# A change to a kernel

A Trainium2 kernel in Tile for eight cores. Each change is traced through the code before it is run; then its result is given, and at the end why.

## The inputs

From the reference program:

~~~python
kernel_name = 'mk_xattn_ffn_d1_seqx_r4_3b9cda'
~~~

The reference program's inputs, by name, type and shape, before any split over the cores:

~~~text
x: bfloat16 [8, 256, 512]
ctx_2048: bfloat16 [8, 256, 512]
mask_Bx1x2048_fk1: bfloat16 [8, 1, 512]
L0_xattn_Wq: bfloat16 [256, 256]
L0_xattn_bq: bfloat16 [256]
L0_xattn_Wk: bfloat16 [256, 256]
L0_xattn_bk: bfloat16 [256]
L0_xattn_Wv: bfloat16 [256, 256]
L0_xattn_bv: bfloat16 [256]
L0_ffn_router_w: bfloat16 [8, 512]
L0_ffn_shared_gate: bfloat16 [352, 512]
L0_ffn_shared_up: bfloat16 [352, 512]
L0_ffn_shared_down: bfloat16 [512, 352]
L0_ffn_w_gate: bfloat16 [8, 352, 512]
L0_ffn_w_up: bfloat16 [8, 352, 512]
L0_ffn_w_down: bfloat16 [8, 512, 352]
~~~

## The kernel

This version passes the check below.

~~~python
import concourse.bass as bass
import concourse.tile as tile
from concourse import mybir
from concourse.kernels.custom_comms.mesh import tile_mesh_allgather_device
AF = mybir.ActivationFunctionType
ALU = mybir.AluOpType
AX = mybir.AxisListType
F32 = mybir.dt.float32
BF = mybir.dt.bfloat16
P = 128
C = 256
T = 512
H = 16
D = 16
E = 8
I = 352
CH = (0, 128, 224)
BIG = 4.0e6
CAP = 64
def input_shard_spec():
    ax = ("core_a", "core_b", "hbm")
    return {
        "x": (ax, None, None),
        "ctx_2048": (ax, None, None),
        "mask_Bx1x2048_fk1": (ax, None, None),
    }
def kernel(tc, ins, outs):
    nc = tc.nc
    x = ins["x"][0]
    ctx = ins["ctx_2048"][0]
    mask = ins["mask_Bx1x2048_fk1"][0]
    out = outs[0]
    from contextlib import ExitStack
    with ExitStack() as st:
        cst = st.enter_context(tc.sbuf_pool(name="cst", bufs=1))
        wp = st.enter_context(tc.sbuf_pool(name="wp", bufs=1))
        act = st.enter_context(tc.sbuf_pool(name="act", bufs=1))
        wk = st.enter_context(tc.sbuf_pool(name="wk", bufs=2))
        x_sb = act.tile([P, 2, T], BF, name="x_sb")
        c_sb = act.tile([P, 2, T], BF, name="c_sb")
        mT = cst.tile([P, 4], BF, name="mT")
        mTf = cst.tile([P, 4], F32, name="mTf")
        bqk = cst.tile([P, 2, 4], F32, name="bqk")
        bqkh = cst.tile([P, 2, 4], BF, name="bqkh")
        bvr = cst.tile([1, C], BF, name="bvr")
        ones = cst.tile([1, P], BF, name="ones")
        rw_sb = cst.tile([E, T], BF, name="rw_sb")
        wT = {n: wp.tile([P, 2, C], BF, name="wT" + n) for n in "kqv"}
        for k in range(2):
            nc.scalar.dma_start(out=x_sb[:, k, :], in_=x[k * P:(k + 1) * P, :])
        nc.scalar.dma_start(out=c_sb[:], in_=ctx.rearrange("(k p) t -> p k t", p=P))
        for n in "kqv":
            nc.sync.dma_start_transpose(out=wT[n][:], in_=ins["L0_xattn_W" + n][:, :])
        nc.vector.memset(bqkh[:], 0.0)
        nc.vector.memset(ones[:], 1.0)
        for n_i, n in enumerate(("L0_xattn_bk", "L0_xattn_bq")):
            src = ins[n].rearrange("(g j d) -> j d g", g=4, j=4)
            for j in range(4):
                nc.gpsimd.dma_start(out=bqkh[32 * j:32 * j + 16, n_i, :], in_=src[j])
        nc.gpsimd.dma_start(out=bvr[:], in_=ins["L0_xattn_bv"].rearrange("(o c) -> o c", o=1))
        nc.gpsimd.dma_start(out=mT[:], in_=mask.rearrange("o (k p) -> p (o k)", p=P))
        nc.gpsimd.dma_start(out=rw_sb[:], in_=ins["L0_ffn_router_w"][:, :])
        wg = [wp.tile([P, 4, 2 * I], BF, name=f"wg{p}") for p in range(4)] + [wp.tile([P, 4, I], BF, name="wg4")]
        wu = [wp.tile([P, 4, 2 * I], BF, name=f"wu{p}") for p in range(4)] + [wp.tile([P, 4, I], BF, name="wu4")]
        wd = [wp.tile([P, 3, 2 * T], BF, name=f"wd{p}") for p in range(4)] + [wp.tile([P, 3, T], BF, name="wd4")]
        def load_w(p):
            if p == 4:
                sg, su, sd = ins["L0_ffn_shared_gate"], ins["L0_ffn_shared_up"], ins["L0_ffn_shared_down"]
            else:
                sg, su = (ins[n][2 * p:2 * p + 2].rearrange("e i h -> (e i) h") for n in ("L0_ffn_w_gate", "L0_ffn_w_up"))
                sd = ins["L0_ffn_w_down"][2 * p:2 * p + 2].rearrange("e h i -> (e h) i")
            nc.sync.dma_start_transpose(out=wg[p][:], in_=sg[:, :])
            nc.sync.dma_start_transpose(out=wu[p][:], in_=su[:, :])
            nc.sync.dma_start_transpose(out=wd[p][:, 0:2, :], in_=sd[:, 0:256])
            nc.sync.dma_start_transpose(out=wd[p][:, 2:3, :], in_=sd[:, 224:352])
        for p in (4, 0, 1, 2, 3):
            load_w(p)
        ident = cst.tile([P, P], BF, name="ident")
        nc.gpsimd.memset(ident[:], 1.0)
        nc.gpsimd.affine_select(out=ident[:], in_=ident[:], pattern=[[-1, P]], base=0,
                                channel_multiplier=1, compare_op=ALU.is_equal, fill=0.0)
        ident32 = cst.tile([P, P], F32, name="ident32")
        triu = cst.tile([P, P], BF, name="triu")
        iot = cst.tile([P, E, CAP], BF, name="iot")
        nc.gpsimd.memset(ident32[:], 1.0)
        nc.gpsimd.affine_select(out=ident32[:], in_=ident32[:], pattern=[[-1, P]], base=0,
                                channel_multiplier=1, compare_op=ALU.is_equal, fill=0.0)
        nc.gpsimd.memset(triu[:], 1.0)
        nc.gpsimd.affine_select(out=triu[:], in_=triu[:], pattern=[[1, P]], base=0,
                                channel_multiplier=-1, compare_op=ALU.is_ge, fill=0.0)
        nc.gpsimd.iota(iot[:], pattern=[[0, E], [1, CAP]], base=1, channel_multiplier=0,
                       allow_small_or_imprecise_dtypes=True)
        wqp = wp.tile([P, 2, H, 32], BF, name="wqp")
        wkp = wp.tile([P, 2, H, 32], BF, name="wkp")
        nc.vector.memset(wkp[:], 0.0)
        nc.vector.memset(wqp[:], 0.0)
        nc.vector.tensor_copy(wkp[:, :, :, 0:16], wT["k"][:].rearrange("p k (h d) -> p k h d", d=D))
        nc.vector.tensor_copy(wqp[:, :, :, 0:16], wT["q"][:].rearrange("p k (h d) -> p k h d", d=D))
        qp = act.tile([P, 4, T], BF, name="qp")
        kp = act.tile([P, 4, T], BF, name="kp")
        va = act.tile([P, 4, H, 17], BF, name="va")
        qin = act.tile([P, 2, T], BF, name="qin")
        rwT = cst.tile([P, 4, E], F32, name="rwT")
        mhalf = cst.tile([P, 1], F32, name="mhalf")
        nc.gpsimd.memset(mhalf[:], -0.5)
        def layernorm(src, dst):
            s6 = wk.tile([P, 6], F32, name="s6")
            mv = wk.tile([P, 2], F32, name="mv")
            rs = wk.tile([P, 1], F32, name="rs")
            nc.vector.bn_stats(out=s6[:], in_=src)
            nc.vector.bn_aggr(out=mv[:], in_=s6[:])
            nc.vector.tensor_scalar(out=rs[:], in0=mv[:, 1:2], scalar1=1e-5, scalar2=None, op0=ALU.add)
            nc.gpsimd.tensor_tensor(out=rs[:], in0=rs[:], in1=mhalf[:], op=ALU.pow)
            nc.vector.tensor_scalar(out=dst, in0=src, scalar1=mv[:, 0:1], scalar2=rs[:], op0=ALU.subtract, op1=ALU.mult)
        for k in range(2):
            layernorm(x_sb[:, k, :], qin[:, k, :])
        nc.vector.tensor_copy(bqk[:], bqkh[:])
        nc.vector.tensor_copy(mTf[:], mT[:])
        ps_s = st.enter_context(tc.psum_pool(name="ps_s", bufs=5))
        ps_o = st.enter_context(tc.psum_pool(name="ps_o", bufs=1))
        ps_m = st.enter_context(tc.psum_pool(name="ps_m", bufs=2))
        def proj(wpad, n_i, src, dst, g):
            pt = ps_m.tile([P, T], F32, name="m")
            for k in range(2):
                nc.tensor.matmul(pt[:], lhsT=wpad[:, k, 4 * g:4 * g + 4, :].rearrange("p h d -> p (h d)"),
                                 rhs=src[:, k, :], start=(k == 0), stop=(k == 1))
            nc.vector.tensor_scalar(out=dst[:, g, :], in0=pt[:], scalar1=bqk[:, n_i, g:g + 1], scalar2=None, op0=ALU.add)
        def projk(g):
            proj(wkp, 0, c_sb, kp, g)
        def projq(g):
            proj(wqp, 1, qin, qp, g)
        def vproj(sc):
            pt = ps_m.tile([P, T], F32, name="m")
            for k in range(2):
                nc.tensor.matmul(pt[:, 0:C], lhsT=c_sb[:, k, sc * P:(sc + 1) * P], rhs=wT["v"][:, k, :],
                                 start=(k == 0), stop=False)
            nc.tensor.matmul(pt[:, 0:C], lhsT=ones[:], rhs=bvr[:], start=False, stop=True)
            nc.vector.tensor_scalar(out=va[:, sc, :, 0:16], in0=pt[:, 0:C].rearrange("p (h d) -> p h d", d=D),
                                    scalar1=mTf[:, sc:sc + 1], scalar2=None, op0=ALU.mult)
            nc.vector.tensor_copy(va[:, sc, :, 16:17], mT[:, sc:sc + 1].unsqueeze(2).to_broadcast([P, H, 1]))
        on = act.tile([P, 4, 2, P], F32, name="on")
        res = act.tile([P, 2, T], F32, name="res")
        osb = act.tile([P, 2, T], BF, name="osb")
        every = [act.tile([P, 8, T], BF, name=f"every{i}") for i in range(2)]
        pw = st.enter_context(tc.sbuf_pool(name="pw", bufs=3))
        pes, ots = {}, {}
        def scores(i):
            g, sc = divmod(i, 4)
            pe = pes[i] = pw.tile([P, 4, T], BF, name="pe")
            tiles = []
            for j in range(4):
                sps = ps_s.tile([P, T], F32, name="s")
                nc.tensor.matmul(sps[:], lhsT=kp[32 * j:32 * j + 32, g, sc * P:(sc + 1) * P],
                                 rhs=qp[32 * j:32 * j + 32, g, :], start=True, stop=True)
                nc.scalar.activation(out=pe[:, j, :], in_=sps[:], func=AF.Exp, scale=0.25)
        def av(i):
            g, sc = divmod(i, 4)
            if sc == 0:
                ots[g] = ps_o.tile([P, 4, 4, 17], F32, name="o")
            ot, pe = ots[g], pes.pop(i)
            for j in range(4):
                for t4 in range(4):
                    first = sc == 0 and j == 0 and t4 == 0
                    last = sc == 3 and j == 3 and t4 == 3
                    nc.tensor.matmul(ot[:, t4, j, :], lhsT=pe[:, j, t4 * P:(t4 + 1) * P],
                                     rhs=va[:, sc, 4 * g + j, :], start=first, stop=last, skip_group_check=True)
            if sc == 3:
                rc = wk.tile([P, 4, 4, 1], F32, name="rc")
                nc.vector.tensor_scalar(out=rc[:], in0=ot[:, :, :, 16:17], scalar1=1e-37, scalar2=None, op0=ALU.max)
                nc.vector.reciprocal(rc[:], rc[:])
                nc.vector.tensor_tensor(out=rc[:], in0=rc[:], in1=mT[:].unsqueeze(2).unsqueeze(3).to_broadcast([P, 4, 4, 1]), op=ALU.mult)
                tile_i, off = g // 2, (g % 2) * 64
                nc.vector.tensor_tensor(out=on[:, :, tile_i, off:off + 64].rearrange("p k (j d) -> p k j d", d=D),
                                        in0=ot[:, :, :, 0:16], in1=rc[:].to_broadcast([P, 4, 4, 16]), op=ALU.mult)
        KC = (P, 96, P)
        def ffn_tile(m):
            xa = ps_m.tile([P, T], F32, name="m")
            for t4 in range(4):
                nc.tensor.transpose(xa[:, t4 * P:(t4 + 1) * P], on[:, t4, m, :], ident32[:])
            yield
            x2 = wk.tile([P, T], F32, name="x2")
            nc.vector.tensor_tensor(out=x2[:], in0=xa[:], in1=x_sb[:, m, :], op=ALU.add)
            xn = wk.tile([P, T], F32, name="xn2")
            layernorm(x2[:], xn[:])
            xb = wk.tile([P, T], BF, name="xb")
            xtp = ps_m.tile([P, T], F32, name="m")
            for t4 in range(4):
                nc.tensor.transpose(xtp[:, t4 * P:(t4 + 1) * P], xn[:, t4 * P:(t4 + 1) * P], ident32[:])
            yield
            xT32 = wk.tile([P, 4, P], F32, name="xT32")
            xT = wk.tile([P, 4, P], BF, name="xT")
            nc.vector.tensor_copy(xT32[:], xtp[:].rearrange("p (k n) -> p k n", k=4))
            nc.scalar.copy(out=xT[:], in_=xtp[:].rearrange("p (k n) -> p k n", k=4))
            nc.vector.tensor_copy(xb[:], xn[:])
            lg = ps_m.tile([P, T], F32, name="m")
            for k in range(4):
                nc.tensor.matmul(lg[:, 0:E], lhsT=xT32[:, k, :], rhs=rwT[:, k, :], start=(k == 0), stop=(k == 3))
            yield
            mx = wk.tile([P, 8], F32, name="mx")
            nm = wk.tile([P, 1], F32, name="nm")
            lgs = wk.tile([P, E], F32, name="lgs")
            msk = wk.tile([P, E], BF, name="msk")
            pr = wk.tile([P, E], F32, name="pr")
            sm = wk.tile([P, 1], F32, name="sm")
            cbh = wk.tile([P, E], BF, name="cbh")
            posm = wk.tile([P, E], F32, name="posm")
            nc.vector.max(out=mx[:], in_=lg[:, 0:E])
            nc.vector.tensor_scalar(out=msk[:], in0=lg[:, 0:E], scalar1=mx[:, 1:2], scalar2=None, op0=ALU.is_ge)
            nc.vector.tensor_copy(lgs[:], lg[:, 0:E])
            pp = ps_m.tile([P, T], F32, name="m")
            nc.tensor.matmul(pp[:, 0:E], lhsT=triu[:], rhs=msk[:], start=True, stop=True)
            yield
            nc.vector.tensor_tensor(out=posm[:], in0=pp[:, 0:E], in1=msk[:], op=ALU.mult)
            oh = wk.tile([P, E, CAP], BF, name="oh")
            nc.vector.tensor_tensor(out=oh[:], in0=iot[:], in1=posm[:].unsqueeze(2).to_broadcast([P, E, CAP]), op=ALU.is_equal)
            xg = wk.tile([P, 4, E * CAP], BF, name="xg")
            for k in range(4):
                gx = ps_m.tile([P, T], F32, name="m")
                nc.tensor.matmul(gx[:], lhsT=xb[:, k * P:(k + 1) * P], rhs=oh[:].rearrange("p e c -> p (e c)"), start=True, stop=True)
                if k % 2:
                    nc.vector.tensor_copy(xg[:, k, :], gx[:])
                else:
                    nc.scalar.copy(out=xg[:, k, :], in_=gx[:])
                if k % 2:
                    yield
            gs = ps_m.tile([P, 3, P], F32, name="m")
            us = ps_m.tile([P, 3, P], F32, name="m")
            for dst, w in ((gs, wg[4]), (us, wu[4])):
                for j in range(3):
                    for k in range(4):
                        nc.tensor.matmul(dst[:, j, :], lhsT=w[:, k, CH[j]:CH[j] + P], rhs=xT[:, k, :],
                                         start=(k == 0), stop=(k == 3))
            yield
            ths = wk.tile([P, 3, P], F32, name="ths")
            nc.scalar.activation(out=ths[:], in_=gs[:], func=AF.Tanh, scale=0.5)
            hs = wk.tile([P, 3, P], BF, name="hs")
            nc.vector.scalar_tensor_tensor(out=hs[:], in0=ths[:], scalar=1.0, in1=us[:], op0=ALU.add, op1=ALU.mult)
            nc.vector.tensor_scalar(out=nm[:], in0=mx[:, 0:1], scalar1=-1.0, scalar2=None, op0=ALU.mult)
            nc.scalar.activation(out=pr[:], in_=lgs[:], func=AF.Exp, bias=nm[:], accum_out=sm[:])
            nc.vector.reciprocal(sm[:], sm[:])
            nc.vector.scalar_tensor_tensor(out=cbh[:], in0=pr[:], scalar=sm[:], in1=msk[:], op0=ALU.mult, op1=ALU.mult)
            ohc = wk.tile([P, E, CAP], BF, name="ohc")
            nc.vector.tensor_tensor(out=ohc[:], in0=oh[:], in1=cbh[:].unsqueeze(2).to_broadcast([P, E, CAP]), op=ALU.mult)
            otp = ps_m.tile([P, 4, P], BF, name="m")
            for p in range(4):
                nc.tensor.transpose(otp[:, p, :], ohc[:, 2 * p:2 * p + 2, :].rearrange("p e c -> p (e c)"), ident[:])
            yield
            ohT = wk.tile([P, 4, P], BF, name="ohT")
            nc.vector.tensor_copy(ohT[:], otp[:])
            ysb = wk.tile([P, 4, T], BF, name="ysb")
            for p in range(4):
                he = wk.tile([P, 2, 3, CAP], BF, name="he")
                for h in range(2):
                    e = 2 * p + h
                    gu = ps_m.tile([P, 2, 3, CAP], F32, name="m")
                    for w_i, w in enumerate((wg[p], wu[p])):
                        for j in range(3):
                            for k in range(4):
                                nc.tensor.matmul(gu[:, w_i, j, :], lhsT=w[:, k, h * I + CH[j]:h * I + CH[j] + P],
                                                 rhs=xg[:, k, e * CAP:(e + 1) * CAP], start=(k == 0), stop=(k == 3))
                    th = wk.tile([P, 3, CAP], F32, name="th")
                    nc.scalar.activation(out=th[:], in_=gu[:, 0], func=AF.Tanh, scale=0.5)
                    nc.vector.scalar_tensor_tensor(out=he[:, h], in0=th[:], scalar=1.0, in1=gu[:, 1], op0=ALU.add, op1=ALU.mult)
                    yield
                yp = ps_m.tile([P, T], F32, name="m")
                for j in range(3):
                    for h in range(2):
                        nc.tensor.matmul(yp[h * 64:h * 64 + 64, :], lhsT=he[0:KC[j], h, j, :],
                                         rhs=wd[p][0:KC[j], j, h * T:(h + 1) * T], start=(j == 0), stop=(j == 2))
                if p % 2:
                    nc.vector.tensor_copy(ysb[:, p, :], yp[:])
                else:
                    nc.scalar.copy(out=ysb[:, p, :], in_=yp[:])
                yield
            acc = ps_m.tile([P, T], F32, name="m")
            for j in range(3):
                nc.tensor.matmul(acc[:], lhsT=hs[0:KC[j], j, :], rhs=wd[4][0:KC[j], j, :], start=(j == 0), stop=False)
            for p in range(4):
                nc.tensor.matmul(acc[:], lhsT=ohT[:, p, :], rhs=ysb[:, p, :], start=False, stop=(p == 3))
            nc.gpsimd.tensor_tensor(out=res[:, m, :], in0=x2[:], in1=xn[:], op=ALU.add)
            nc.vector.scalar_tensor_tensor(out=osb[:, m, :], in0=acc[:], scalar=0.5, in1=res[:, m, :], op0=ALU.mult, op1=ALU.add)
        def send(m):
            tile_mesh_allgather_device(tc, every[m][:], osb[:, m, :], "R p f -> S p R f", replica_groups=[list(range(8))])
            nc.sync.dma_start(out=out[:, m * P:(m + 1) * P, :].rearrange("r p f -> p r f"), in_=every[m][:])
        def rwprep():
            rps = ps_m.tile([P, 4, E], BF, name="m")
            for k in range(4):
                nc.tensor.transpose(rps[:, k, :], rw_sb[:, k * P:(k + 1) * P], ident[0:E, 0:E])
            nc.vector.tensor_copy(rwT[:], rps[:])
        def step(gen, n=1):
            for _ in range(n):
                if next(gen, StopIteration) is StopIteration:
                    return False
            return True
        f0, f1 = ffn_tile(0), ffn_tile(1)
        fill = {0: [lambda: vproj(1), lambda: projk(1)], 1: [lambda: vproj(2), lambda: projq(1)],
                2: [lambda: vproj(3), lambda: projk(2)], 3: [lambda: projq(2)],
                4: [lambda: projk(3)], 5: [lambda: projq(3)], 6: [rwprep]}
        with tc.manual_schedule(engines={mybir.EngineType.PE}):
            projk(0)
            projq(0)
            scores(0)
            vproj(0)
            for i in range(16):
                if i < 15:
                    scores(i + 1)
                av(i)
                for fn in fill.get(i, ()):
                    fn()
                if i >= 8:
                    step(f0, 1)
            step(f0, 2)
            while True:
                a = step(f1)
                b = step(f0)
                if not a:
                    break
            while step(f0):
                pass
        send(0)
        send(1)
~~~

## The check

Each version is built for the chip and then run in the instruction-level simulator with its race detector on. The run must end, and the outputs must be finite and agree with the reference within bounds. A version can fail by a data race, a semaphore race, a deadlock, NaN or inf, wrong values, a read of memory that it has not written, or a refusal by the build. The simulator fills memory that was never written with NaN and refuses most reads of bytes that still belong to an earlier tile. Tile gives a tile its slot at its first write; tiles of one tag take their slots in the order in which the code first writes them, while other ready work may be reordered; a deadlock over slots is found when the kernel is built. The race detector takes semaphore waits and drains, with what follows from them, as order. Queue order serves between TensorE's matmuls and transposes, except in the row-tile case below; on another engine it does not order a compute instruction's write after an earlier compute instruction's read, whatever the distance. It also counts as data races, when nothing orders them, two engines on one PSUM bank and 32-partition quadrant, reads included; two matmuls from different row tiles of one tiling mode into one bank and quadrant; and two Pool instructions in which different Q7 cores both read or both write the same 16 partitions, the cores being counted from each operand's start partition. A wait on an engine's compute instruction covers its earlier compute instructions. Most reads of SBUF or PSUM bytes last written under another tensor's name are refused, padding included.

## Change 1, to the kernel above

~~~diff
--- before.py
+++ after.py
@@ -38,28 +38,23 @@
         wk = st.enter_context(tc.sbuf_pool(name="wk", bufs=2))
         x_sb = act.tile([P, 2, T], BF, name="x_sb")
         c_sb = act.tile([P, 2, T], BF, name="c_sb")
-        mT = cst.tile([P, 4], BF, name="mT")
-        mTf = cst.tile([P, 4], F32, name="mTf")
-        bqk = cst.tile([P, 2, 4], F32, name="bqk")
-        bqkh = cst.tile([P, 2, 4], BF, name="bqkh")
-        bvr = cst.tile([1, C], BF, name="bvr")
+        rows = cst.tile([1, 2 * C + C + T], BF, name="rows")
+        colf = cst.tile([P, 12], F32, name="colf")
+        browp = cst.tile([1, 2 * H, 32], BF, name="browp")
         ones = cst.tile([1, P], BF, name="ones")
         rw_sb = cst.tile([E, T], BF, name="rw_sb")
+        mhalf = cst.tile([P, 1], F32, name="mhalf")
         wT = {n: wp.tile([P, 2, C], BF, name="wT" + n) for n in "kqv"}
-        for k in range(2):
-            nc.scalar.dma_start(out=x_sb[:, k, :], in_=x[k * P:(k + 1) * P, :])
-        nc.scalar.dma_start(out=c_sb[:], in_=ctx.rearrange("(k p) t -> p k t", p=P))
-        for n in "kqv":
-            nc.sync.dma_start_transpose(out=wT[n][:], in_=ins["L0_xattn_W" + n][:, :])
-        nc.vector.memset(bqkh[:], 0.0)
-        nc.vector.memset(ones[:], 1.0)
-        for n_i, n in enumerate(("L0_xattn_bk", "L0_xattn_bq")):
-            src = ins[n].rearrange("(g j d) -> j d g", g=4, j=4)
-            for j in range(4):
-                nc.gpsimd.dma_start(out=bqkh[32 * j:32 * j + 16, n_i, :], in_=src[j])
-        nc.gpsimd.dma_start(out=bvr[:], in_=ins["L0_xattn_bv"].rearrange("(o c) -> o c", o=1))
-        nc.gpsimd.dma_start(out=mT[:], in_=mask.rearrange("o (k p) -> p (o k)", p=P))
-        nc.gpsimd.dma_start(out=rw_sb[:], in_=ins["L0_ffn_router_w"][:, :])
+        wqp = wp.tile([P, 2, H, 32], BF, name="wqp")
+        wkp = wp.tile([P, 2, H, 32], BF, name="wkp")
+        qp = act.tile([P, 4, T], BF, name="qp")
+        kp = act.tile([P, 4, T], BF, name="kp")
+        va = act.tile([P, 4, H, 17], BF, name="va")
+        qin = act.tile([P, 2, T], BF, name="qin")
+        rwT = cst.tile([P, 4, E], BF, name="rwT")
+        bvr = rows[:, 2 * C:3 * C]
+        mrow = rows[:, 3 * C:3 * C + T]
+        mTf = colf[:, 8:12]
         wg = [wp.tile([P, 4, 2 * I], BF, name=f"wg{p}") for p in range(4)] + [wp.tile([P, 4, I], BF, name="wg4")]
         wu = [wp.tile([P, 4, 2 * I], BF, name=f"wu{p}") for p in range(4)] + [wp.tile([P, 4, I], BF, name="wu4")]
         wd = [wp.tile([P, 3, 2 * T], BF, name=f"wd{p}") for p in range(4)] + [wp.tile([P, 3, T], BF, name="wd4")]
@@ -73,36 +68,6 @@
             nc.sync.dma_start_transpose(out=wu[p][:], in_=su[:, :])
             nc.sync.dma_start_transpose(out=wd[p][:, 0:2, :], in_=sd[:, 0:256])
             nc.sync.dma_start_transpose(out=wd[p][:, 2:3, :], in_=sd[:, 224:352])
-        for p in (4, 0, 1, 2, 3):
-            load_w(p)
-        ident = cst.tile([P, P], BF, name="ident")
-        nc.gpsimd.memset(ident[:], 1.0)
-        nc.gpsimd.affine_select(out=ident[:], in_=ident[:], pattern=[[-1, P]], base=0,
-                                channel_multiplier=1, compare_op=ALU.is_equal, fill=0.0)
-        ident32 = cst.tile([P, P], F32, name="ident32")
-        triu = cst.tile([P, P], BF, name="triu")
-        iot = cst.tile([P, E, CAP], BF, name="iot")
-        nc.gpsimd.memset(ident32[:], 1.0)
-        nc.gpsimd.affine_select(out=ident32[:], in_=ident32[:], pattern=[[-1, P]], base=0,
-                                channel_multiplier=1, compare_op=ALU.is_equal, fill=0.0)
-        nc.gpsimd.memset(triu[:], 1.0)
-        nc.gpsimd.affine_select(out=triu[:], in_=triu[:], pattern=[[1, P]], base=0,
-                                channel_multiplier=-1, compare_op=ALU.is_ge, fill=0.0)
-        nc.gpsimd.iota(iot[:], pattern=[[0, E], [1, CAP]], base=1, channel_multiplier=0,
-                       allow_small_or_imprecise_dtypes=True)
-        wqp = wp.tile([P, 2, H, 32], BF, name="wqp")
-        wkp = wp.tile([P, 2, H, 32], BF, name="wkp")
-        nc.vector.memset(wkp[:], 0.0)
-        nc.vector.memset(wqp[:], 0.0)
-        nc.vector.tensor_copy(wkp[:, :, :, 0:16], wT["k"][:].rearrange("p k (h d) -> p k h d", d=D))
-        nc.vector.tensor_copy(wqp[:, :, :, 0:16], wT["q"][:].rearrange("p k (h d) -> p k h d", d=D))
-        qp = act.tile([P, 4, T], BF, name="qp")
-        kp = act.tile([P, 4, T], BF, name="kp")
-        va = act.tile([P, 4, H, 17], BF, name="va")
-        qin = act.tile([P, 2, T], BF, name="qin")
-        rwT = cst.tile([P, 4, E], F32, name="rwT")
-        mhalf = cst.tile([P, 1], F32, name="mhalf")
-        nc.gpsimd.memset(mhalf[:], -0.5)
         def layernorm(src, dst):
             s6 = wk.tile([P, 6], F32, name="s6")
             mv = wk.tile([P, 2], F32, name="mv")
@@ -112,19 +77,71 @@
             nc.vector.tensor_scalar(out=rs[:], in0=mv[:, 1:2], scalar1=1e-5, scalar2=None, op0=ALU.add)
             nc.gpsimd.tensor_tensor(out=rs[:], in0=rs[:], in1=mhalf[:], op=ALU.pow)
             nc.vector.tensor_scalar(out=dst, in0=src, scalar1=mv[:, 0:1], scalar2=rs[:], op0=ALU.subtract, op1=ALU.mult)
+        order = st.enter_context(tc.manual_schedule(engines={mybir.EngineType.PE, mybir.EngineType.Pool, mybir.EngineType.SP}))
+        nc.sync.dma_start(out=x_sb[:], in_=x.rearrange("(k p) t -> p k t", p=P))
+        nc.scalar.dma_start(out=c_sb[:], in_=ctx.rearrange("(k p) t -> p k t", p=P))
+        for n in "kqv":
+            nc.sync.dma_start_transpose(out=wT[n][:], in_=ins["L0_xattn_W" + n][:, :])
+        nc.scalar.dma_start(out=rw_sb[:], in_=ins["L0_ffn_router_w"][:, :])
+        for p in (4, 0, 1, 2, 3):
+            load_w(p)
+        nc.gpsimd.dma_start(out=rows[:, 0:C], in_=ins["L0_xattn_bk"].rearrange("(o c) -> o c", o=1))
+        nc.gpsimd.dma_start(out=rows[:, C:2 * C], in_=ins["L0_xattn_bq"].rearrange("(o c) -> o c", o=1))
+        nc.gpsimd.dma_start(out=mrow, in_=mask[:, :])
+        nc.gpsimd.dma_start(out=bvr, in_=ins["L0_xattn_bv"].rearrange("(o c) -> o c", o=1))
+        nc.gpsimd.memset(mhalf[:], -0.5)
+        nc.gpsimd.memset(wqp[:], 0.0)
+        nc.vector.memset(browp[:], 0.0)
+        nc.vector.memset(ones[:], 1.0)
+        nc.vector.memset(wkp[:], 0.0)
+        nc.vector.tensor_copy(wkp[:, :, :, 0:16], wT["k"][:].rearrange("p k (h d) -> p k h d", d=D))
+        nc.vector.tensor_copy(browp[:, :, 0:16], rows[:, 0:2 * C].rearrange("p (h d) -> p h d", d=D))
         for k in range(2):
             layernorm(x_sb[:, k, :], qin[:, k, :])
-        nc.vector.tensor_copy(bqk[:], bqkh[:])
-        nc.vector.tensor_copy(mTf[:], mT[:])
+        nc.vector.tensor_copy(wqp[:, :, :, 0:16], wT["q"][:].rearrange("p k (h d) -> p k h d", d=D))
+        ident = cst.tile([P, P], BF, name="ident")
+        ident32 = cst.tile([P, P], F32, name="ident32")
+        triu = cst.tile([P, P], BF, name="triu")
+        iot = cst.tile([P, E, CAP], BF, name="iot")
+        nc.gpsimd.memset(ident[:], 1.0)
+        nc.gpsimd.affine_select(out=ident[:], in_=ident[:], pattern=[[-1, P]], base=0,
+                                channel_multiplier=1, compare_op=ALU.is_equal, fill=0.0)
+        nc.gpsimd.memset(ident32[:], 1.0)
+        nc.gpsimd.affine_select(out=ident32[:], in_=ident32[:], pattern=[[-1, P]], base=0,
+                                channel_multiplier=1, compare_op=ALU.is_equal, fill=0.0)
+        nc.gpsimd.memset(triu[:], 1.0)
+        nc.gpsimd.affine_select(out=triu[:], in_=triu[:], pattern=[[1, P]], base=0,
+                                channel_multiplier=-1, compare_op=ALU.is_ge, fill=0.0)
+        nc.gpsimd.iota(iot[:], pattern=[[0, E], [1, CAP]], base=1, channel_multiplier=0,
+                       allow_small_or_imprecise_dtypes=True)
         ps_s = st.enter_context(tc.psum_pool(name="ps_s", bufs=5))
         ps_o = st.enter_context(tc.psum_pool(name="ps_o", bufs=1))
         ps_m = st.enter_context(tc.psum_pool(name="ps_m", bufs=2))
+        tail = [0, 0]
+        def mt(shape, dt):
+            if not tail[0]:
+                return ps_m.tile(shape, dt, name="m")
+            tail[1] += 1
+            return ps_s.tile(shape, dt, name="s") if tail[1] % 7 < 5 else ps_m.tile(shape, dt, name="m")
+        def evac(out, in_, n):
+            if tail[0] and n % 2 == 0:
+                nc.scalar.copy(out=out, in_=in_)
+            else:
+                nc.vector.tensor_copy(out, in_)
+        def cols():
+            pt = ps_m.tile([P, T], F32, name="m")
+            for n in range(8):
+                nc.tensor.matmul(pt[:, n:n + 1], lhsT=browp[:, 4 * n:4 * n + 4, :].rearrange("p h d -> p (h d)"), rhs=ones[:, 0:1],
+                                 start=True, stop=True)
+            for n in range(4):
+                nc.tensor.matmul(pt[:, 8 + n:9 + n], lhsT=mrow[:, n * P:(n + 1) * P], rhs=ones[:, 0:1], start=True, stop=True)
+            nc.vector.tensor_copy(colf[:], pt[:, 0:12])
         def proj(wpad, n_i, src, dst, g):
             pt = ps_m.tile([P, T], F32, name="m")
             for k in range(2):
                 nc.tensor.matmul(pt[:], lhsT=wpad[:, k, 4 * g:4 * g + 4, :].rearrange("p h d -> p (h d)"),
                                  rhs=src[:, k, :], start=(k == 0), stop=(k == 1))
-            nc.vector.tensor_scalar(out=dst[:, g, :], in0=pt[:], scalar1=bqk[:, n_i, g:g + 1], scalar2=None, op0=ALU.add)
+            nc.vector.tensor_scalar(out=dst[:, g, :], in0=pt[:], scalar1=colf[:, 4 * n_i + g:4 * n_i + g + 1], scalar2=None, op0=ALU.add)
         def projk(g):
             proj(wkp, 0, c_sb, kp, g)
         def projq(g):
@@ -134,10 +151,10 @@
             for k in range(2):
                 nc.tensor.matmul(pt[:, 0:C], lhsT=c_sb[:, k, sc * P:(sc + 1) * P], rhs=wT["v"][:, k, :],
                                  start=(k == 0), stop=False)
-            nc.tensor.matmul(pt[:, 0:C], lhsT=ones[:], rhs=bvr[:], start=False, stop=True)
+            nc.tensor.matmul(pt[:, 0:C], lhsT=ones[:], rhs=bvr, start=False, stop=True)
             nc.vector.tensor_scalar(out=va[:, sc, :, 0:16], in0=pt[:, 0:C].rearrange("p (h d) -> p h d", d=D),
                                     scalar1=mTf[:, sc:sc + 1], scalar2=None, op0=ALU.mult)
-            nc.vector.tensor_copy(va[:, sc, :, 16:17], mT[:, sc:sc + 1].unsqueeze(2).to_broadcast([P, H, 1]))
+            nc.vector.tensor_copy(va[:, sc, :, 16:17], mTf[:, sc:sc + 1].unsqueeze(2).to_broadcast([P, H, 1]))
         on = act.tile([P, 4, 2, P], F32, name="on")
         res = act.tile([P, 2, T], F32, name="res")
         osb = act.tile([P, 2, T], BF, name="osb")
@@ -168,34 +185,35 @@
                 rc = wk.tile([P, 4, 4, 1], F32, name="rc")
                 nc.vector.tensor_scalar(out=rc[:], in0=ot[:, :, :, 16:17], scalar1=1e-37, scalar2=None, op0=ALU.max)
                 nc.vector.reciprocal(rc[:], rc[:])
-                nc.vector.tensor_tensor(out=rc[:], in0=rc[:], in1=mT[:].unsqueeze(2).unsqueeze(3).to_broadcast([P, 4, 4, 1]), op=ALU.mult)
+                nc.vector.tensor_tensor(out=rc[:], in0=rc[:], in1=mTf.unsqueeze(2).unsqueeze(3).to_broadcast([P, 4, 4, 1]), op=ALU.mult)
                 tile_i, off = g // 2, (g % 2) * 64
                 nc.vector.tensor_tensor(out=on[:, :, tile_i, off:off + 64].rearrange("p k (j d) -> p k j d", d=D),
                                         in0=ot[:, :, :, 0:16], in1=rc[:].to_broadcast([P, 4, 4, 16]), op=ALU.mult)
         KC = (P, 96, P)
         def ffn_tile(m):
-            xa = ps_m.tile([P, T], F32, name="m")
+            xa = mt([P, T], F32)
             for t4 in range(4):
                 nc.tensor.transpose(xa[:, t4 * P:(t4 + 1) * P], on[:, t4, m, :], ident32[:])
-            yield
             x2 = wk.tile([P, T], F32, name="x2")
             nc.vector.tensor_tensor(out=x2[:], in0=xa[:], in1=x_sb[:, m, :], op=ALU.add)
             xn = wk.tile([P, T], F32, name="xn2")
             layernorm(x2[:], xn[:])
-            xb = wk.tile([P, T], BF, name="xb")
-            xtp = ps_m.tile([P, T], F32, name="m")
-            for t4 in range(4):
-                nc.tensor.transpose(xtp[:, t4 * P:(t4 + 1) * P], xn[:, t4 * P:(t4 + 1) * P], ident32[:])
-            yield
-            xT32 = wk.tile([P, 4, P], F32, name="xT32")
-            xT = wk.tile([P, 4, P], BF, name="xT")
-            nc.vector.tensor_copy(xT32[:], xtp[:].rearrange("p (k n) -> p k n", k=4))
-            nc.scalar.copy(out=xT[:], in_=xtp[:].rearrange("p (k n) -> p k n", k=4))
-            nc.vector.tensor_copy(xb[:], xn[:])
-            lg = ps_m.tile([P, T], F32, name="m")
-            for k in range(4):
-                nc.tensor.matmul(lg[:, 0:E], lhsT=xT32[:, k, :], rhs=rwT[:, k, :], start=(k == 0), stop=(k == 3))
-            yield
+            xb = wk.tile([P, 2, T], BF, name="xb")
+            nc.vector.tensor_copy(xb[:, 0, :], xn[:])
+            nc.vector.tensor_tensor(out=xb[:, 1, :], in0=xn[:], in1=xb[:, 0, :], op=ALU.subtract)
+            nc.gpsimd.tensor_tensor(out=res[:, m, :], in0=x2[:], in1=xn[:], op=ALU.add)
+            yield
+            xtp = mt([P, 2, 4, P], BF)
+            xT = wk.tile([P, 2, 4, P], BF, name="xT")
+            for h in range(2):
+                for t4 in range(4):
+                    nc.tensor.transpose(xtp[:, h, t4, :], xb[:, h, t4 * P:(t4 + 1) * P], ident[:])
+            for h in range(2):
+                evac(xT[:, h], xtp[:, h], h)
+            yield
+            lg = mt([P, T], F32)
+            for k in range(8):
+                nc.tensor.matmul(lg[:, 0:E], lhsT=xT[:, k // 4, k % 4, :], rhs=rwT[:, k % 4, :], start=(k == 0), stop=(k == 7))
             mx = wk.tile([P, 8], F32, name="mx")
             nm = wk.tile([P, 1], F32, name="nm")
             lgs = wk.tile([P, E], F32, name="lgs")
@@ -203,82 +221,85 @@
             pr = wk.tile([P, E], F32, name="pr")
             sm = wk.tile([P, 1], F32, name="sm")
             cbh = wk.tile([P, E], BF, name="cbh")
-            posm = wk.tile([P, E], F32, name="posm")
+            posm = wk.tile([P, E], BF, name="posm")
             nc.vector.max(out=mx[:], in_=lg[:, 0:E])
             nc.vector.tensor_scalar(out=msk[:], in0=lg[:, 0:E], scalar1=mx[:, 1:2], scalar2=None, op0=ALU.is_ge)
             nc.vector.tensor_copy(lgs[:], lg[:, 0:E])
-            pp = ps_m.tile([P, T], F32, name="m")
+            yield
+            gs = mt([P, 3, P], F32)
+            us = mt([P, 3, P], F32)
+            def shared(dst, w):
+                for j in range(3):
+                    for k in range(4):
+                        nc.tensor.matmul(dst[:, j, :], lhsT=w[:, k, CH[j]:CH[j] + P], rhs=xT[:, 0, k, :],
+                                         start=(k == 0), stop=(k == 3))
+            shared(gs, wg[4])
+            ths = wk.tile([P, 3, P], F32, name="ths")
+            nc.scalar.activation(out=ths[:], in_=gs[:], func=AF.Tanh, scale=0.5)
+            yield
+            shared(us, wu[4])
+            hs = wk.tile([P, 3, P], BF, name="hs")
+            nc.vector.scalar_tensor_tensor(out=hs[:], in0=ths[:], scalar=1.0, in1=us[:], op0=ALU.add, op1=ALU.mult)
+            yield
+            pp = mt([P, T], F32)
             nc.tensor.matmul(pp[:, 0:E], lhsT=triu[:], rhs=msk[:], start=True, stop=True)
-            yield
             nc.vector.tensor_tensor(out=posm[:], in0=pp[:, 0:E], in1=msk[:], op=ALU.mult)
             oh = wk.tile([P, E, CAP], BF, name="oh")
             nc.vector.tensor_tensor(out=oh[:], in0=iot[:], in1=posm[:].unsqueeze(2).to_broadcast([P, E, CAP]), op=ALU.is_equal)
+            yield
             xg = wk.tile([P, 4, E * CAP], BF, name="xg")
             for k in range(4):
-                gx = ps_m.tile([P, T], F32, name="m")
-                nc.tensor.matmul(gx[:], lhsT=xb[:, k * P:(k + 1) * P], rhs=oh[:].rearrange("p e c -> p (e c)"), start=True, stop=True)
-                if k % 2:
-                    nc.vector.tensor_copy(xg[:, k, :], gx[:])
-                else:
-                    nc.scalar.copy(out=xg[:, k, :], in_=gx[:])
+                gx = mt([P, T], F32)
+                nc.tensor.matmul(gx[:], lhsT=xb[:, 0, k * P:(k + 1) * P], rhs=oh[:].rearrange("p e c -> p (e c)"), start=True, stop=True)
+                evac(xg[:, k, :], gx[:], k)
                 if k % 2:
                     yield
-            gs = ps_m.tile([P, 3, P], F32, name="m")
-            us = ps_m.tile([P, 3, P], F32, name="m")
-            for dst, w in ((gs, wg[4]), (us, wu[4])):
-                for j in range(3):
-                    for k in range(4):
-                        nc.tensor.matmul(dst[:, j, :], lhsT=w[:, k, CH[j]:CH[j] + P], rhs=xT[:, k, :],
-                                         start=(k == 0), stop=(k == 3))
-            yield
-            ths = wk.tile([P, 3, P], F32, name="ths")
-            nc.scalar.activation(out=ths[:], in_=gs[:], func=AF.Tanh, scale=0.5)
-            hs = wk.tile([P, 3, P], BF, name="hs")
-            nc.vector.scalar_tensor_tensor(out=hs[:], in0=ths[:], scalar=1.0, in1=us[:], op0=ALU.add, op1=ALU.mult)
             nc.vector.tensor_scalar(out=nm[:], in0=mx[:, 0:1], scalar1=-1.0, scalar2=None, op0=ALU.mult)
             nc.scalar.activation(out=pr[:], in_=lgs[:], func=AF.Exp, bias=nm[:], accum_out=sm[:])
             nc.vector.reciprocal(sm[:], sm[:])
             nc.vector.scalar_tensor_tensor(out=cbh[:], in0=pr[:], scalar=sm[:], in1=msk[:], op0=ALU.mult, op1=ALU.mult)
             ohc = wk.tile([P, E, CAP], BF, name="ohc")
             nc.vector.tensor_tensor(out=ohc[:], in0=oh[:], in1=cbh[:].unsqueeze(2).to_broadcast([P, E, CAP]), op=ALU.mult)
-            otp = ps_m.tile([P, 4, P], BF, name="m")
-            for p in range(4):
-                nc.tensor.transpose(otp[:, p, :], ohc[:, 2 * p:2 * p + 2, :].rearrange("p e c -> p (e c)"), ident[:])
-            yield
+            ysb = wk.tile([P, 4, T], BF, name="ysb")
             ohT = wk.tile([P, 4, P], BF, name="ohT")
-            nc.vector.tensor_copy(ohT[:], otp[:])
-            ysb = wk.tile([P, 4, T], BF, name="ysb")
-            for p in range(4):
-                he = wk.tile([P, 2, 3, CAP], BF, name="he")
-                for h in range(2):
-                    e = 2 * p + h
-                    gu = ps_m.tile([P, 2, 3, CAP], F32, name="m")
-                    for w_i, w in enumerate((wg[p], wu[p])):
-                        for j in range(3):
-                            for k in range(4):
-                                nc.tensor.matmul(gu[:, w_i, j, :], lhsT=w[:, k, h * I + CH[j]:h * I + CH[j] + P],
-                                                 rhs=xg[:, k, e * CAP:(e + 1) * CAP], start=(k == 0), stop=(k == 3))
-                    th = wk.tile([P, 3, CAP], F32, name="th")
-                    nc.scalar.activation(out=th[:], in_=gu[:, 0], func=AF.Tanh, scale=0.5)
-                    nc.vector.scalar_tensor_tensor(out=he[:, h], in0=th[:], scalar=1.0, in1=gu[:, 1], op0=ALU.add, op1=ALU.mult)
-                    yield
-                yp = ps_m.tile([P, T], F32, name="m")
+            he = {}
+            def down(p):
+                yp = mt([P, T], F32)
                 for j in range(3):
                     for h in range(2):
-                        nc.tensor.matmul(yp[h * 64:h * 64 + 64, :], lhsT=he[0:KC[j], h, j, :],
+                        nc.tensor.matmul(yp[h * 64:h * 64 + 64, :], lhsT=he[p][0:KC[j], h, j, :],
                                          rhs=wd[p][0:KC[j], j, h * T:(h + 1) * T], start=(j == 0), stop=(j == 2))
-                if p % 2:
-                    nc.vector.tensor_copy(ysb[:, p, :], yp[:])
-                else:
-                    nc.scalar.copy(out=ysb[:, p, :], in_=yp[:])
+                evac(ysb[:, p, :], yp[:], p)
+            for e in range(E):
+                p, h = divmod(e, 2)
+                if h == 0:
+                    he[p] = wk.tile([P, 2, 3, CAP], BF, name="he")
+                gu = mt([P, 2, 3, CAP], F32)
+                for w_i, w in enumerate((wg[p], wu[p])):
+                    for j in range(3):
+                        for k in range(4):
+                            nc.tensor.matmul(gu[:, w_i, j, :], lhsT=w[:, k, h * I + CH[j]:h * I + CH[j] + P],
+                                             rhs=xg[:, k, e * CAP:(e + 1) * CAP], start=(k == 0), stop=(k == 3))
+                th = wk.tile([P, 3, CAP], F32, name="th")
+                nc.scalar.activation(out=th[:], in_=gu[:, 0], func=AF.Tanh, scale=0.5)
+                nc.vector.scalar_tensor_tensor(out=he[p][:, h], in0=th[:], scalar=1.0, in1=gu[:, 1], op0=ALU.add, op1=ALU.mult)
                 yield
-            acc = ps_m.tile([P, T], F32, name="m")
+                if e == 0:
+                    otp = mt([P, 4, P], BF)
+                    for p4 in range(4):
+                        nc.tensor.transpose(otp[:, p4, :], ohc[:, 2 * p4:2 * p4 + 2, :].rearrange("p e c -> p (e c)"), ident[:])
+                    nc.vector.tensor_copy(ohT[:], otp[:])
+                if e >= 2 and h == 0:
+                    down(p - 1)
+            down(3)
+            yield
+            acc = mt([P, T], F32)
             for j in range(3):
                 nc.tensor.matmul(acc[:], lhsT=hs[0:KC[j], j, :], rhs=wd[4][0:KC[j], j, :], start=(j == 0), stop=False)
             for p in range(4):
                 nc.tensor.matmul(acc[:], lhsT=ohT[:, p, :], rhs=ysb[:, p, :], start=False, stop=(p == 3))
-            nc.gpsimd.tensor_tensor(out=res[:, m, :], in0=x2[:], in1=xn[:], op=ALU.add)
             nc.vector.scalar_tensor_tensor(out=osb[:, m, :], in0=acc[:], scalar=0.5, in1=res[:, m, :], op0=ALU.mult, op1=ALU.add)
+            yield
         def send(m):
             tile_mesh_allgather_device(tc, every[m][:], osb[:, m, :], "R p f -> S p R f", replica_groups=[list(range(8))])
             nc.sync.dma_start(out=out[:, m * P:(m + 1) * P, :].rearrange("r p f -> p r f"), in_=every[m][:])
@@ -287,35 +308,33 @@
             for k in range(4):
                 nc.tensor.transpose(rps[:, k, :], rw_sb[:, k * P:(k + 1) * P], ident[0:E, 0:E])
             nc.vector.tensor_copy(rwT[:], rps[:])
-        def step(gen, n=1):
+        f0, f1 = ffn_tile(0), ffn_tile(1)
+        def step(f, n=1):
             for _ in range(n):
-                if next(gen, StopIteration) is StopIteration:
-                    return False
-            return True
-        f0, f1 = ffn_tile(0), ffn_tile(1)
+                next(f, None)
         fill = {0: [lambda: vproj(1), lambda: projk(1)], 1: [lambda: vproj(2), lambda: projq(1)],
                 2: [lambda: vproj(3), lambda: projk(2)], 3: [lambda: projq(2)],
                 4: [lambda: projk(3)], 5: [lambda: projq(3)], 6: [rwprep]}
-        with tc.manual_schedule(engines={mybir.EngineType.PE}):
-            projk(0)
-            projq(0)
-            scores(0)
-            vproj(0)
-            for i in range(16):
-                if i < 15:
-                    scores(i + 1)
-                av(i)
-                for fn in fill.get(i, ()):
-                    fn()
-                if i >= 8:
-                    step(f0, 1)
-            step(f0, 2)
-            while True:
-                a = step(f1)
-                b = step(f0)
-                if not a:
-                    break
-            while step(f0):
-                pass
+        pre = {8: 1, 10: 1, 11: 0}
+        post = {9: 1, 10: 1, 11: 2, 12: 2, 13: 2, 14: 2, 15: 2}
+        projk(0)
+        cols()
+        projq(0)
+        scores(0)
+        vproj(0)
+        for i in range(16):
+            if i < 15:
+                scores(i + 1)
+            step(f0, pre.get(i, 0))
+            av(i)
+            for fn in fill.get(i, ()):
+                fn()
+            step(f0, post.get(i, 0))
+        tail[0] = 1
+        for n0, n1 in ((1, 1), (1, 1), (1, 1), (1, 1), (1, 1), (0, 6), (0, 1), (0, 4), (2, 1), (3, 6)):
+            step(f0, n0)
+            step(f1, n1)
+        step(f0, 30)
+        step(f1, 30)
         send(0)
         send(1)
~~~

### Trace

1. Hunks in order.
 - Prologue: `mT`, `bqk`, `bqkh` and the separate `bvr` go. `rows`, `colf`, `browp` arrive. `bvr`, `mrow`, `mTf` become slices. `rwT` becomes BF.
 - The building of `ident`, `ident32`, `triu` and `iot` moves below the prologue layernorms. `manual_schedule` now names PE, Pool and SP, and is entered through `st`.
 - Loads: `x_sb` is one SP DMA; biases and mask go into `rows` on Pool; `wqp` is zeroed on Pool.
 - New helpers `mt`, `evac`, `cols`. `proj`, `vproj` and `rc` use `colf`/`mTf`.
 - `ffn_tile`: bf16 high and low halves for the router, BF `posm`, new segment order, `he` as a dict, `down` delayed.
 - Main loop: `pre`, `post`, then a tail in which `mt` also draws on tag "s".

2. Do the bias columns match the old layout? `browp` is [1, 32, 32]; heads 0 to 15 come from `rows[:, 0:C]` (bk) and 16 to 31 from bq. Trip n=0 uses heads 0 to 3, lhsT [1,128], rhs [1,1], output `pt[:, 0:1]`, so partition 32j+d receives bk[16j+d]. Trip n=5 takes heads 20 to 23, which is bq with g=1, read as column 4*1+1=5. The old `bqkh[32*j:...]` held the same element. Entries 16 to 31 of each head come from `nc.vector.memset(browp[:], 0.0)`. The mask trip n=3 reads `mrow[:, 384:512]` into column 11, the old `mT[p, 3]`. The layout agrees.

3. Does `start=True` twelve times in one bank lose a column? Each matmul is a whole group. The Trainium skill's PSUM page says `first_mm` clears bits, not data, so earlier columns keep their values. All K=1 operands sit on partition 0, one row tile. `nc.vector.tensor_copy(colf[:], pt[:, 0:12])` reads only the 12 written columns.

4. Are all bytes of `rows` written before use? Slices 0:256, 256:512, `mrow` 768:1280 and `bvr` 512:768 cover all 1280 columns, each by its DMA under the name `rows`. `ones` and `mhalf` are set before their readers; `wqp` is zeroed on Pool and then filled on VectorE, an overlap that Tile tracks and puts a wait on.

5. Can the fixed Pool order block? It runs DMAs, memsets, two `pow` operations, the constants, then for each tile `pow` and `res`. The first `pow` waits on VectorE statistics of `x_sb`, which comes from the first SP DMA. Nothing in that chain needs `ident`. `ident` is first needed in `rwprep` at i=6, PE work that no earlier Pool instruction awaits. `res` needs `x2` and `xn`, and `xn` follows that tile's `pow`. No cycle. SP order is loads into bufs=1 tiles, none awaiting a slot, then the sends.

6. Pool operands: `res`, `x2`, `xn`, `rs` and `mhalf` are all SBUF and all start at partition 0, so each Q7 core keeps to its own partitions. No Pool operand is in PSUM.

7. Number the segments of `ffn_tile`: 1 xa/layernorm, 2 xtp, 3 lg, 4 gs, 5 us, 6 pp/oh, 7 and 8 gx, 9 e=0, 10 otp and e=1, 11 e=2, 12 down(0) and e=3, 13 e=4, 14 down(1) and e=5, 15 e=6, 16 down(2) and e=7, 17 down(3), 18 acc, 19 end. In the main loop f0 takes segment 1 at `pre[8]`, 2 after i=9, 3 before and 4 after av(10), 5 and 6 after 11, 7 and 8 after 12, 9 and 10 after 13, 11 and 12 after 14, 13 and 14 after 15. Segment 1 reads `on[:, t4, 0, :]`, completed at av(7). `rwT` is built at i=6, before segment 3. f1 starts after av(15), when `on[..., 1, :]` is full.

8. Does the delayed `down` run `he` out of two slots? he[0] is first written in segment 9 and he[1] in 11; he[2] in 13 needs he[0] freed, and down(0) stands in segment 12, ahead on PE. he[3] in 15 needs he[1], read by down(1) in 14. Across tiles: the tail pairs f0's 15, 16, 17, 18, 19 with f1's 1 to 5. f1 reaches segment 9 only in the (0,6) round, after f0's down(3). Two slots suffice.

9. Do PSUM tiles deadlock? `gs` and `us` are both requested in segment 4, but `us` gets its slot at its first write in segment 5. Between them on PE come scores(12) and av(11), or in the tail f0's end. `gs` is freed by the tanh, which needs only `gs`; `us` by `hs`, which needs `ths`. Every other "m" or "s" tile is filled by one contiguous PE run and then read by an instruction that Tile does not make wait for anything later on PE. In the tail, counts 1 to 4 give "s", 5 and 6 "m", 7 "s". The last scores(15) tiles are freed by exponentials whose `pe` slots free at av. Banks stay 5+1+2=8.

10. Do the new PSUM shapes fit one bank? `xtp` [P,2,4,P] BF is 2*4*128*2 = 2048 bytes, exactly a bank. Transposes of BF into BF with 128 even columns land on aligned pairs. `evac` reads halves; copies on ScalarE and VectorE of h=0 and h=1 touch one bank in the tail. Could they collide? The Tile page's bank tracking serializes two engines on a bank of one tensor, so it closes.

11. Values: the router sums k=0..7 in one group, `xT[:, 0]` for the high part and `xT[:, 1]` for the residue, against `rwT[:, k % 4]`. The pair keeps about 16 bits; `rw_sb` is already BF, so the BF `rwT` loses nothing. `posm` holds integers up to 128, exact in bf16. `gx` uses `xb[:, 0]`, the old `xb`. A top-2 flip needs a near tie at about 1e-5, unlikely but possible.

12. Other slots of `wk`: x2, xn2, xb, xT, hs, oh, ohc, ohT, xg and ysb are each used once per tile, two tiles, two slots. SBUF growth is about 4 KiB in `cst`; the `wk` changes cancel (+2, +2, -4 KiB). The sum stands near 192 KiB of about 208.

13. Do the sends suffer from SP and Pool being fixed? `out` DMA 0 waits on gather 0 before SP continues; every core issues gather 0 first, so none waits on a peer's gather 1. The gather's inner instructions are not printed.

14. Weighing: no fault was found. The riskiest new access is `he[2]` reusing the slot of `he[0]` under a fixed PE order, closed by `if e >= 2 and h == 0: down(p - 1)` in the segment before. What remains is the unseen gather under a Pool and SP order (D), then a router tie (F). A pass is expected.

Verdict before the run: it passes the check (chance of passing: 80 in 100).

### Result

The version read memory that it had not written, or went out of bounds.

~~~text
concourse.bass_interp.WorkerFailure: Worker process crashed during simulation: 1 (exit code 1), 2 (exit code 1), 3 (exit code 1), 4 (exit code 1), 5 (exit code 1), 6 (exit code 1), 7 (exit code 1), 8 (exit code 1)
Worker 1 raised RuntimeError: Attempt to read data for sbuf tensor colf_109 (id: 9) accessed memory that's uninitialized
(The other workers' errors are in this exception's `raised`, and on stderr.)
~~~

## Trying a fix

The message says that worker 1 read bytes of the SBUF tensor `colf_109` (id 9) that had never been written. The only writer of `colf` is the last line of `cols()`, `nc.vector.tensor_copy(colf[:], pt[:, 0:12])`. The main sequence calls `projk(0)` first and `cols()` second. `projk(0)` ends in `proj` with `n_i` = 0 and `g` = 0, so its `tensor_scalar` takes `colf[:, 0:1]` as `scalar1`. That read is traced before the write, so Tile orders the write after the read and gives the read no producer. The call order set this off; before the change `bqk` was filled above all projections. A repair must put the write first. Moving `cols()` above `projk(0)` does so for every bias column and for `mTf`. No other printed tile is read before its writer.

~~~diff
--- before.py
+++ after.py
@@ -318,6 +318,6 @@
         pre = {8: 1, 10: 1, 11: 0}
         post = {9: 1, 10: 1, 11: 2, 12: 2, 13: 2, 14: 2, 15: 2}
+        cols()
         projk(0)
-        cols()
         projq(0)
         scores(0)
~~~

With `cols()` first, all 12 columns are written before `projk(0)` reads column 0, and Tile puts a wait on that pair. `cols()` needs only `browp`, `ones` and `rows`, none of which waits on TensorE, and it takes one of the two "m" slots, freed by its own copy, so no slot cycle arises. The early stop hid everything later: the gathers under fixed Pool and SP orders, and a near tie in the router. Those keep the chance below certainty. Chance of passing: 77 in 100.

The patched version passed the check.

The pass confirms the read order as the fault and shows no second one in the simulator; the patched version was not run on a chip. The patch cures it. It gives up one overlap: under the fixed PE order the matmuls of `projk(0)`, which do not read `colf`, now stand behind those of `cols()` and so behind the bias and mask loads. Placing `cols()` between those matmuls and their bias add would also serve.

## Why change 1 failed

Tile tracks dependencies from the accesses to each tile as instructions are traced, so a read is ordered only after writes traced before it. In the first kernel `nc.vector.tensor_copy(bqk[:], bqkh[:])` was traced before any `proj`, which protected the same add.

A chip would be exposed too: by the code, `kp[:, 0, :]` would get stale SBUF bytes in place of the `bk` bias, so the keys of heads 0 to 3 would be wrong. That offset is the same for every key of a head, so the softmax would cancel it up to rounding, unless the bytes are large, inf or NaN (not run).

The trace in hindsight. Step 2 checked that `colf` columns hold the right values and step 3 that `pt[:, 0:12]` is written before the copy, but neither asked when `colf` itself is first read. Step 4 made the written-before-read check for `rows`, `ones`, `mhalf` and `wqp` and left out `colf`. No step walked the first calls of the main sequence. Step 14's "no fault was found", its expected pass and its list of what remained at risk were therefore wrong.

Step 7's numbering and step 8's tail pairing hold. After `post[15]: 2` f0 has taken segments 1 to 14, so the five (1, 1) rounds pair f0's 15 to 19 with f1's 1 to 5, and `down(3)` in 17 precedes f1's segment 9. The patched version leaves both untouched, and its run raised neither the gather nor the router tie that step 14 feared.

To carry over. When a change replaces a tile filled in the prologue by one computed in a helper, find the helper's call and every earlier call that reads the tile: Tile orders a read only after writes traced before it.
